# Self-attention scores for the first query tile: one 256-column matmul over both key halves, with the two partial sums joined on the vector engine

A Trainium2 kernel in raw Bass, reviewed for correctness before it was run.

## The reference

~~~python
import numpy as np
import jax
import jax.numpy as jnp
def _softmax(x, axis=-1):
    return jax.nn.softmax(x, axis=axis)
def _gelu(x):
    return jax.nn.gelu(x, approximate=True)
def _silu(x):
    return jax.nn.silu(x)
def _sigmoid(x):
    return jax.nn.sigmoid(x)
def _layernorm(x, axis=-1, eps=1e-05):
    m = jnp.mean(x, axis=axis, keepdims=True)
    v = jnp.var(x, axis=axis, keepdims=True)
    return (x - m) / jnp.sqrt(v + eps)
def _scatter_add(tgt, idx, src, axis=0):
    return tgt.at[idx].add(src)
def _segment_sum(src, seg, n):
    return jax.ops.segment_sum(src, seg, n)
kernel_name = 'mk_decoder_postln_d1_seqx_r4_81af96'
def setup_inputs(seed: int=0):
    np.random.seed(seed)
    _w = jnp.asarray
    def _rec_inputs():
        import jax
        import jax.numpy as jnp
        _rk = jax.random.key(seed)
        x = 7.22e-05 + 1 * jax.random.normal(jax.random.fold_in(_rk, 1), (4, 512, 512), jnp.float32)
        _lenS = 512 - jax.random.randint(jax.random.fold_in(_rk, 7), (4,), 0, max(1, 512 // 4) + 1, jnp.int32)
        _lenS2 = 512 - jax.random.randint(jax.random.fold_in(_rk, 8), (4,), 0, max(1, 512 // 4) + 1, jnp.int32)
        _ctx_2048P = jax.random.normal(jax.random.fold_in(_rk, 11), (4, 16, 512), jnp.float32)
        _ctx_2048c = jax.random.dirichlet(jax.random.fold_in(_rk, 511), 0.3 * jnp.ones((16,), jnp.float32), (4, 512))
        _ctx_2048t = jnp.einsum('bsk,bkd->bsd', _ctx_2048c, _ctx_2048P)
        _ctx_2048t = _ctx_2048t * jax.lax.rsqrt(jnp.mean(jnp.square(_ctx_2048t)) + 1e-12) * 0.953939
        ctx_2048 = 4.13588e-05 + 0.999923 * (_ctx_2048t + 0.3 * jax.random.normal(jax.random.fold_in(_rk, 611), (4, 512, 512), jnp.float32))
        return (x, ctx_2048)
    x, ctx_2048 = _rec_inputs()
    def _L0_attn_setup():
        import jax, jax.numpy as jnp
        import numpy as np
        key = jax.random.key(seed)
        ks = jax.random.split(key, 5)
        B, S, D = (1, 1024, 512)
        H, Dh = (16, 128)
        scale = 1.0 / np.sqrt(D).astype(np.float32)
        return {'x': jax.random.normal(ks[0], (B, S, D), dtype=jnp.float32), 'W_K': jax.random.normal(ks[1], (H, Dh, D), dtype=jnp.float32) * scale, 'W_Q': jax.random.normal(ks[2], (H, Dh, D), dtype=jnp.float32) * scale, 'W_V': jax.random.normal(ks[3], (H, Dh, D), dtype=jnp.float32) * scale, 'W_O': jax.random.normal(ks[4], (D, H * Dh), dtype=jnp.float32) * scale}
    _L0_attn_all = _L0_attn_setup()
    _L0_attn_in = {k: v for k, v in _L0_attn_all.items() if k in ('W_K', 'W_Q', 'W_V', 'W_O')}
    del _L0_attn_all
    def _L0_xattn_setup():
        import jax, jax.numpy as jnp
        import numpy as np
        N_HEAD = 8
        key = jax.random.key(seed)
        k1, k2, k3 = jax.random.split(key, 3)
        B, D, L = (4, 256, 512)
        q = jax.random.normal(k1, (B, D, L), dtype=jnp.float32)
        k = jax.random.normal(k2, (B, D, L), dtype=jnp.float32)
        v = jax.random.normal(k3, (B, D, L), dtype=jnp.float32)
        gamma = jnp.ones((), dtype=jnp.float32)
        return {'q': q, 'k': k, 'v': v, 'gamma': gamma}
    _L0_xattn_all = _L0_xattn_setup()
    _L0_xattn_in = {k: v for k, v in _L0_xattn_all.items() if k in ('gamma',)}
    del _L0_xattn_all
    def _L0_ffn_setup():
        import jax, jax.numpy as jnp
        import numpy as np
        EPS = 1e-08
        def rms_norm(x, eps=EPS):
            mean = jnp.mean(x, axis=-1, keepdims=True)
            var = jnp.var(x, axis=-1, keepdims=True)
            return (x - mean) / jnp.sqrt(var + eps)
        def activation_quant(x):
            s = 127.0 / jnp.max(jnp.abs(x), axis=-1, keepdims=True)
            return jnp.clip(jnp.round(s * x), -128, 127) / s
        def ternary_matmul(x, w):
            return jnp.matmul(x, jnp.sign(w).T)
        key = jax.random.key(seed)
        k0, k1, k2, k3 = jax.random.split(key, 4)
        B, S, D, H = (4, 512, 512, 2048)
        x = jax.random.normal(k0, (B, S, D), dtype=jnp.float32)
        W_g = jax.random.normal(k1, (H, D), dtype=jnp.float32) * 0.01
        W_u = jax.random.normal(k2, (H, D), dtype=jnp.float32) * 0.01
        W_d = jax.random.normal(k3, (D, H), dtype=jnp.float32) * 0.01
        return {'x': x, 'W_g': W_g, 'W_u': W_u, 'W_d': W_d}
    _L0_ffn_all = _L0_ffn_setup()
    _L0_ffn_in = {k: v for k, v in _L0_ffn_all.items() if k in ('W_g', 'W_u', 'W_d')}
    del _L0_ffn_all
    return {'x': x, 'ctx_2048': ctx_2048, 'L0_attn_W_K': _L0_attn_in['W_K'], 'L0_attn_W_Q': _L0_attn_in['W_Q'], 'L0_attn_W_V': _L0_attn_in['W_V'], 'L0_attn_W_O': _L0_attn_in['W_O'], 'L0_xattn_gamma': _L0_xattn_in['gamma'], 'L0_ffn_W_g': _L0_ffn_in['W_g'], 'L0_ffn_W_u': _L0_ffn_in['W_u'], 'L0_ffn_W_d': _L0_ffn_in['W_d']}
def reference(x, ctx_2048, L0_attn_W_K, L0_attn_W_Q, L0_attn_W_V, L0_attn_W_O, L0_xattn_gamma, L0_ffn_W_g, L0_ffn_W_u, L0_ffn_W_d):
    import jax
    import jax.numpy as jnp
    def _L0_attn_ref(x, W_K, W_Q, W_V, W_O):
        import jax, jax.numpy as jnp
        import numpy as np
        b, pos, d_model = x.shape
        d_head = W_K.shape[1]
        k = jnp.einsum('ihd,bpd->biph', W_K, x)
        q = jnp.einsum('ihd,bpd->biph', W_Q, x)
        v = jnp.einsum('ihd,bpd->biph', W_V, x)
        scores = jnp.einsum('biph,biqh->biqp', k, q)
        mask = jnp.tril(jnp.ones((pos, pos), dtype=x.dtype))
        masked = scores * mask - jnp.float32(10000000000.0) * (1.0 - mask)
        attn = jax.nn.softmax(masked / jnp.sqrt(jnp.float32(d_head)), axis=-1)
        z = jnp.einsum('biqp,biph->biqh', attn, v)
        z_flat = jnp.transpose(z, (0, 2, 1, 3)).reshape(b, pos, -1)
        out = jnp.einsum('df,bqf->bqd', W_O, z_flat)
        return out
    def _L0_xattn_ref(q, k, v, gamma):
        import jax, jax.numpy as jnp
        import numpy as np
        N_HEAD = 8
        B, Dq, Lq = q.shape
        Dv, Lk = (v.shape[-2], v.shape[-1])
        h = N_HEAD
        dq = Dq // h
        dv = Dv // h
        qh = q.reshape(B, h, dq, Lq)
        kh = k.reshape(B, h, dq, Lk)
        vh = v.reshape(B, h, dv, Lk)
        scale = 1.0 / jnp.sqrt(jnp.asarray(dq, dtype=q.dtype))
        qk = jnp.einsum('bhdq,bhdl->bhql', qh, kh) * scale
        sm = jax.nn.softmax(qk, axis=-1)
        ret = jnp.einsum('bhql,bhdl->bhdq', sm, vh)
        ret = ret.reshape(B, Dv, Lq)
        return gamma * ret
    def _L0_ffn_ref(x, W_g, W_u, W_d):
        import jax, jax.numpy as jnp
        import numpy as np
        EPS = 1e-08
        def rms_norm(x, eps=EPS):
            mean = jnp.mean(x, axis=-1, keepdims=True)
            var = jnp.var(x, axis=-1, keepdims=True)
            return (x - mean) / jnp.sqrt(var + eps)
        def activation_quant(x):
            s = 127.0 / jnp.max(jnp.abs(x), axis=-1, keepdims=True)
            return jnp.clip(jnp.round(s * x), -128, 127) / s
        def ternary_matmul(x, w):
            return jnp.matmul(x, jnp.sign(w).T)
        xq = activation_quant(rms_norm(x))
        g = jax.nn.silu(ternary_matmul(xq, W_g))
        u = ternary_matmul(xq, W_u)
        p = g * u
        return ternary_matmul(p, W_d)
    x = _layernorm(x + _L0_attn_ref(x, L0_attn_W_K, L0_attn_W_Q, L0_attn_W_V, L0_attn_W_O), axis=-1)
    x = _layernorm(x + _L0_xattn_ref(x, ctx_2048, ctx_2048, L0_xattn_gamma), axis=-1)
    x = _layernorm(x + _L0_ffn_ref(x, L0_ffn_W_g, L0_ffn_W_u, L0_ffn_W_d), axis=-1)
    return x
_drawn_inputs = setup_inputs
def setup_inputs(seed=0):
    import zlib
    import numpy as np
    out = dict(_drawn_inputs(seed))
    spreads = {}
    factors = {}
    for name, (base, spread) in spreads.items():
        noise = np.random.default_rng([zlib.crc32(name.encode()), seed]).standard_normal(out[name].shape)
        drawn = base * np.exp(spread * noise) if base else spread * noise
        out[name] = jnp.asarray(drawn.astype(out[name].dtype))
    for name, factor in factors.items():
        out[name] = (out[name] * factor).astype(out[name].dtype)
    return out
~~~

## The kernel before

This version passed the check below.

Parts that the change does not touch are left out, as marked.

~~~python
import math
from contextlib import ExitStack
from dataclasses import dataclass
import numpy as np
import concourse.bass as bass
from concourse import mybir
F32 = mybir.dt.float32
F32R = mybir.dt.float32r
BF16 = mybir.dt.bfloat16
ALU = mybir.AluOpType
ACT = mybir.ActivationFunctionType
AX = mybir.AxisListType
P = 128
B, S, D = 4, 512, 512
H, DH = 16, 128
XH, XD = 8, 64
HID = 2048
NT = S // P
NC = D // P
NHT = HID // P
SPLIT = ((0, 0), (0, 1), (1, 0))
SCALE = 1.0 / math.sqrt(DH)
XSCALE = 1.0 / math.sqrt(XD)
MASKED = -1.0e10
LN_EPS = 1e-5
FFN_EPS = 1e-8
ROUND = 1.5 * 2.0 ** 23
def chunk_of(x, c):
    return x.rearrange("p (n c) -> p c n", c=NC)[:, c, :]
class Norm:
    def __init__(self, ctx, nc, name):
        sb = lambda n, shape: ctx.enter_context(nc.sbuf_tensor(f"{name}_{n}", shape, F32))
# ... lines 33 to 36 left out
        sem = lambda n: ctx.enter_context(nc.semaphore(f"{name}_{n}"))
# ... lines 38 to 54 left out
class Plan:
    K = 1024
    def __init__(self, ctx, nc, kib):
        self.nc = nc
        self.slab = ctx.enter_context(nc.sbuf_tensor("plan", [P, kib * self.K // 4], F32))
# ... lines 60 to 63 left out
class Programs:
    sync: object
    gpsimd: object
    tensor: object
    scalar: object
    vector: object
class ContextRows:
    def __init__(self, ctx, nc, context, gamma):
        sb = lambda n, shape: ctx.enter_context(nc.sbuf_tensor(n, shape, F32))
        sem = lambda n: ctx.enter_context(nc.semaphore(n))
        self.context, self.gamma_in = context, gamma
        self.tiles = context.rearrange("b (t p) d -> p (b t) d", p=P)
        self.kept = nc.dram_tensor("context_halves", (B, S, 2, D), F32).ap()
# ... lines 77 to 109 left out
class Signs:
    def __init__(self, ctx, nc):
        sem = lambda n: ctx.enter_context(nc.semaphore(n))
        self.gu = [nc.dram_tensor(f"sign_{n}_kept", (P, NC, HID), BF16).ap() for n in ("g", "u")]
        self.d = nc.dram_tensor("sign_d_kept", (P, NHT * D), F32).ap()
# ... lines 115 to 117 left out
    def load_part(self, sp, n):
        c, half = n // 2, slice(n % 2 * HID // 2, (n % 2 + 1) * HID // 2)
        for out, x in ((self.gT, self.gu[0]), (self.uT, self.gu[1])):
            sp.dma_start(out[:, c, half], x[:, c, half]).then_inc(self.loaded, 16)
def norm_stats(nc, dve, k, norm, tiles, eps, n, first=False):
    if not first:
        wait_apart(dve, k, norm.done, n)
# ... lines 125 to 128 left out
def norm_var(nc, dve, k, norm, eps, n):
# ... lines 130 to 133 left out
    dve.wait_ge(norm.aggr_done, n + 1)
    nc.vector.tensor_scalar(norm.var[:], norm.mv[:, :, 1], eps, None, ALU.add).then_inc(norm.var_ready, 1)
def norm_apply(nc, dve, norm, tiles, outs, n, each=False):
    dve.wait_ge(norm.rstd_ready, n + 1)
    for t, x in enumerate(tiles):
# ... lines 139 to 149 left out
    if t == 0:
        dve.wait_ge(norm.rstd_ready, n + 1)
    last = nc.vector.tensor_scalar(out, x, norm.mv[:, t, 0:1], norm.rstd[:, t:t + 1], ALU.subtract, ALU.mult)
    if t == NT - 1:
        last.then_inc(norm.done, 1)
def norm_tiles(acc, b):
    return [acc[:, b * NT + t, :] for t in range(NT)]
def norm_gpsimd(nc, pool, norm, minus_half, n):
    pool.wait_ge(norm.var_ready, n + 1)
    nc.gpsimd.tensor_tensor(norm.rstd[:], norm.var[:], minus_half[:], ALU.pow).then_inc(norm.rstd_ready, 1)
def attention(nc, ctx, plan, banks, x_in, wk, wq, wv, wo, wg, wu, wd, acc, signs, rows, k, norm, cross):
    x_v = x_in.rearrange("b (t p) d -> p (b t) d", p=P)
    E, R = 4, 32
    AHEAD = 3
    ITEMS = H * B
    BEGIN = ["x0", "x1", "x2", "x3", "k0", "x4", "x5", "q0", "x6", "x7", "v0", "s0",
             "k1", "x8", "x9", "q1", "x10", "x11", "v1", "s1",
             "k2", "x12", "x13", "q2", "x14", "x15", "v2", "s2"]
    s_at = [sum(P * (u + 1) for u in range(t)) for t in range(NT)]
    NPAIR = P * NT * (NT + 1) // 2
    NPROB = NT * (NT + 1) // 2
    PCOLS, VCOLS = NPROB * R, NT * R
    SLAB = PCOLS + VCOLS
    p_at = [sum(NT - u for u in range(j)) for j in range(NT)]
    TURNS = ((0, 0, 1), (1, 0, 2), (2, 0, 2), (2, 2, 1), (3, 0, 2), (3, 2, 2))
    sb = lambda n, shape, dt=F32: ctx.enter_context(nc.sbuf_tensor(n, shape, dt))
    sem = lambda n: ctx.enter_context(nc.semaphore(n))
    halves_of = lambda n, kib, step, shape: [plan.at(f"{n}_{p}", kib + step * i, shape, F32R) for i, p in enumerate(("hi", "lo"))]
    raw = dict(zip(("wk", "wq", "wv", "wo"), rows.nat))
    xT = halves_of("xT", 0, 32, [P, NC, B * S])
    wT = {n: halves_of(f"{n}T", kib, 2, [P, D]) for n, kib in (("wk", 64), ("wq", 68), ("wv", 72), ("wo", 84))}
    w_turned = {n: plan.at(f"{n}_turned", 76 + 2 * i, [P, D]) for i, n in enumerate(raw)}
    kT = halves_of("kT", 88, 2, [P, S])
    qT = halves_of("qT", 92, 2, [P, S])
    zT = [halves_of("zT", 96, 2, [P, S]), halves_of("zT_last", 88, 2, [P, S])]
    probs = plan.at("probs", 100, [P, NPAIR])
    turned = plan.at("turned", 105, [P, E, SLAB])
    placed = [plan.at("placed", 112, [P, E, SLAB]), plan.at("placed_last", 76, [P, E, SLAB])]
    f_turned = plan.at("f_turned", 119, [P, D])
    sign_gu = [plan.at(f"sign_{n}", 121 + i, [P, NC, P], BF16) for i, n in enumerate("gu")]
    sign_d = plan.at("sign_d", 123, [P, D])
    halves = plan.at("ctx_halves", 125, [P, 2, D], F32R)
    pT = [halves_of(f"pT{i}", 129 + 10 * i, 5, [P, E, PCOLS]) for i in range(2)]
    v = [halves_of(f"v{i}", 149 + 4 * i, 2, [P, NT, E, R]) for i in range(2)]
    raw_ffn = rows.pair
    low = sb("neg_max", [P, B, NT])
    total = sb("prob_sum", [P, B, NT])
    recip = sb("prob_recip", [P, B, NT])
    scratch = [nc.dram_tensor(f"turned_scratch{i}", (P, E, SLAB), F32).ap() for i in range(2)]
    k_bank, q_bank, v_bank, z_bank = banks[0:4]
    s_bank = banks[4:8]
    FIRST = ITEMS - B
    Z_BANK = (z_bank, k_bank, z_bank, k_bank)
    X_BANK = {t: s_bank[t] if t < NT else (z_bank, s_bank[0], z_bank, s_bank[1])[t % NT] for t in range(B * NT)}
    x_loaded = [sem(f"x_loaded{t}") for t in range(B * NT)]
    w_loaded = {n: sem(f"{n}_loaded") for n in raw}
    w_turn = {n: sem(f"{n}_turn_done") for n in raw}
    w_hi = {n: sem(f"{n}_hi") for n in raw}
    w_lo = {n: sem(f"{n}_lo") for n in raw}
    f_loaded = {n: sem(f"{n}_loaded") for n in ("wg", "wu", "wd")}
    f_turn, signed, signs_kept = sem("ffn_turned"), sem("ffn_signed"), signs.kept
    xt_full, xt_hi, xt_lo = sem("xt_full"), sem("xt_hi"), sem("xt_lo")
    k_full, k_hi, k_lo = sem("k_full"), sem("k_hi"), sem("k_lo")
    q_full, q_hi, q_lo = sem("q_full"), sem("q_hi"), sem("q_lo")
    v_full, v_turn = sem("v_full"), sem("v_turned")
    scores_full, logits_ready, exp_done = sem("scores_full"), sem("logits_ready"), sem("exp_done")
    p_turn, written, landed = sem("probs_turned"), sem("turned_written"), sem("turned_landed")
    recip_ready = sem("recip_ready")
    pv_hi, p_lo, v_lo = sem("probs_values_hi"), sem("probs_lo"), sem("values_lo")
    z_full, z_hi, z_lo = sem("z_full"), sem("z_hi"), sem("z_lo")
    o_full, o_added = sem("o_full"), sem("o_added")
    def landed_probs(i):
        return placed[i][:, :, 0:PCOLS]
    def landed_values(i):
        return placed[i][:, :, PCOLS:SLAB].rearrange("p a (j s) -> p j a s", j=NT)
    def load_projection(eng, name, w, h):
        w_h = w[bass.ds(h, 1), :, :].rearrange("o (a s) (e j) -> e s (o a) j", s=R, e=E)
        for e in range(E):
            eng.dma_start(raw[name][e * R:(e + 1) * R, :].rearrange("s (a j) -> s a j", a=E),
                          w_h[e]).then_inc(w_loaded[name], 16)
    def load_output(eng, h):
        for e in range(E):
            eng.dma_start(raw["wo"][e * R:(e + 1) * R, :].rearrange("s (g r) -> s g r", r=R),
                          wo[:, bass.ds(h * DH + e * R, R)].rearrange("(g s) r -> s g r", s=R)).then_inc(w_loaded["wo"], 16)
    def load_gate_up(eng, name, h):
        w, slot = {"wg": (wg, 0), "wu": (wu, 1)}[name]
        w_h = w[bass.ds(h * P, P), :].rearrange("(a s) (e j) -> e s a j", s=R, e=E)
        for e in range(E):
            eng.dma_start(raw_ffn[e * R:(e + 1) * R, slot, :].rearrange("s (a j) -> s a j", a=E),
                          w_h[e]).then_inc(f_loaded[name], 16)
    def load_down(eng, h):
        for e in range(E):
            eng.dma_start(raw_ffn[e * R:(e + 1) * R, 0, :].rearrange("s (g r) -> s g r", r=R),
                          wd[:, bass.ds(h * P + e * R, R)].rearrange("(g s) r -> s g r", s=R)).then_inc(f_loaded["wd"], 16)
    def sync(sp):
        def exchange(i, par, loads=None, landing=0):
            sp.wait_ge(p_turn, i + 1)
            sp.dma_start(scratch[par], turned[:]).then_inc(written, 16)
            if loads:
                loads()
# ... lines 250 to 254 left out
            elif i > 0:
                sp.wait_ge(p_lo, min(i, FIRST + 2))
            for c in range(E):
                sp.dma_start(placed[landing][c * R:(c + 1) * R, :, :],
# ... lines 259 to 317 left out
        with sp.Fori(0, H - 2) as h:
            for b in range(B):
                step(h, b, True)
        for b in range(B):
            step(H - 2, b, False)
        loads(H - 1, 0, False)
        exchange(FIRST + 2, 0, lambda: loads(H - 1, 1, False), landing=1)
        loads(H - 1, 2, False)
        exchange(FIRST + 3, 1)
        keep_signs(H - 1, 0)
# ... lines 328 to 363 left out
                weight_lo("wk", h + 2)
                weight_lo("wo", h + 1)
            if b == 1:
                weight_lo("wv", h + 2)
            halves_lo(h * B + b + 1, (b + 1) % 2)
            if b == 0:
                weight_lo("wq", h + 2)
            if b == 3:
                rows.split(nc, pool, halves, k, h)
        with pool.Fori(0, H - 1) as h:
            for b in range(B):
                step(h, b)
        weight_lo("wo", H)
        halves_lo(FIRST + 1, 1)
        pool.wait_ge(v_full, ITEMS)
        cross.clear_values(pool)
        halves_lo(FIRST + 2, 0, 1)
        norm_gpsimd(nc, pool, norm, k.minus_half, 0)
        halves_lo(FIRST + 3, 1)
        rows.split(nc, pool, halves, k, H - 1)
        pool.wait_ge(rows.split_done, H + 1)
        cross.begin_gpsimd(pool)
    def tensor(pe):
        def project(name, b, bank, full):
            w = wT[name]
            n = 0
            for wp, xp in SPLIT:
                for c in range(NC):
                    n += 1
                    last = nc.tensor.matmul(bank[:], w[wp][:, c * P:(c + 1) * P], xT[xp][:, c, b * S:(b + 1) * S],
                                            start=(n == 1), stop=(n == 3 * NC))
            last.then_inc(full, 1)
        def scores():
            for t in range(NT):
                for n, (qp, kp) in enumerate(SPLIT):
                    last = nc.tensor.matmul(s_bank[t][:, 0:(t + 1) * P], qT[qp][:, t * P:(t + 1) * P],
                                            kT[kp][:, 0:(t + 1) * P], start=(n == 0), stop=(n == 2))
                last.then_inc(scores_full, 1)
        def values_product(i, b, bank):
            if not isinstance(i, int):
                pe.wait_ge(z_lo, i + 1)
            elif i > FIRST + 1:
                pe.wait_ge(z_lo, i)
            else:
                pe.wait_ge(z_lo, FIRST + 1)
            pe.wait_ge(v_lo, i + 1)
            pe.wait_ge(p_lo, i + 1)
            n = 0
            for j in range(NT):
                for vp, pp in SPLIT:
                    n += 1
                    last_mm = nc.tensor.matmul(bank[:, j * P:S].rearrange("p (t a s) -> p t a s", a=E, s=R),
                                               v[b % 2][vp][:, j].rearrange("p a s -> p (a s)"),
                                               pT[b % 2][pp][:].rearrange("p a (n s) -> p n a s", s=R)[:, p_at[j]:p_at[j] + NT - j],
                                               start=(n == 1), stop=(n == 3 * NT))
            last_mm.then_inc(z_full, 1)
        def output_product(i, second=0):
            pe.wait_ge(z_lo, i + 2)
            for t in range(NT):
                if isinstance(i, int) and i > FIRST:
                    pe.wait_ge(o_added, (i - 1) * NT + (t + 1))
                for n, (zp, wp) in enumerate(SPLIT):
                    last_mm = nc.tensor.matmul(s_bank[t][:], zT[second][zp][:, t * P:(t + 1) * P], wT["wo"][wp][:],
                                               start=(n == 0), stop=(n == 2))
                last_mm.then_inc(o_full, 1)
        pe.wait_ge(k.ready, 1)
        for name in BEGIN:
            what, n = name[0], int(name[1:])
            if what == "x":
# ... lines 433 to 439 left out
                for c in range(NC):
                    last = nc.tensor.transpose(X_BANK[n][:, c * P:(c + 1) * P], chunk_of(acc[:, n, :], c), k.ident[:])
                last.then_inc(xt_full, 1)
            elif what == "s":
# ... lines 444 to 513 left out
    def scalar(act):
# ... lines 515 to 520 left out
        def exps(i, par):
            for t in range(NT):
                cols = slice(s_at[t], s_at[t] + (t + 1) * P)
                act.wait_ge(logits_ready, i * NT + (t + 1))
                nc.scalar.activation(probs[:, cols], probs[:, cols], ACT.Exp, bias=low[:, par, t:t + 1], scale=-1.0,
                                     accum_out=total[:, par, t:t + 1]).then_inc(exp_done, 1)
        def halves_hi(i, par, landing=0):
# ... lines 528 to 542 left out
        for name in BEGIN:
# ... lines 544 to 554 left out
            elif what == "k":
                act.wait_ge(k_full, n + 1)
                hi(kT[0][:], k_bank, k_hi)
            elif what == "q":
                act.wait_ge(q_full, n + 1)
                hi(qT[0][:], q_bank, q_hi)
            elif what == "s" and n < 2:
                exps(n, n)
                if n == 1:
                    halves_hi(0, 0)
        def step(h, b):
            i = h * B + b
            exps(i + 2, (b + 2) % B)
            act.wait_ge(k_full, i + AHEAD + 1)
            hi(kT[0][:], k_bank, k_hi)
            if b == 0:
                weight_hi("wk", h + 2)
# ... lines 572 to 579 left out
            act.wait_ge(q_full, i + AHEAD + 1)
            hi(qT[0][:], q_bank, q_hi)
            if b == 0:
                weight_hi("wq", h + 2)
# ... lines 584 to 592 left out
        act.wait_ge(k_full, ITEMS)
        hi(kT[0][:], k_bank, k_hi)
        weight_hi("wo", H)
        halves_hi(FIRST + 1, 1)
        act.wait_ge(q_full, ITEMS)
        hi(qT[0][:], q_bank, q_hi)
        sign(H - 1, 0)
        exps(FIRST + 3, 3)
        z_hi_of(0)
        halves_hi(FIRST + 2, 0, 1)
        z_hi_of(1)
        sign(H - 1, 1)
        sign(H - 1, 2)
        z_hi_of(2)
        halves_hi(FIRST + 3, 1)
        for pair in range(2):
            cross.values_hi(act, pair)
        cross.first_queries_hi(act)
        for pair in range(2, 4):
            cross.values_hi(act, pair)
        z_hi_of(3)
        cross.begin_scalar(act)
    def vector(dve):
        def lo(parts, bank, hi_done, n, done):
            dve.wait_ge(hi_done, n)
            nc.vector.tensor_tensor(parts[1][:], bank[:], parts[0][:].bitcast(F32), ALU.subtract).then_inc(done, 1)
        def turn_views(out, x, chunked):
            if not chunked:
                return out, x
            return out.rearrange("p (a c s) -> p a c s", a=E, c=NC), x.rearrange("p (a r c) -> p a c r", a=E, c=NC)
        def turn_weight(name, n):
            if not isinstance(n, int) or n > 1:
                dve.wait_ge(w_lo[name], n - 1)
            dve.wait_ge(w_loaded[name], n * (16 * E))
            nc.vector.transpose(*turn_views(w_turned[name][:], raw[name][:], name != "wo")).then_inc(w_turn[name], 1)
        def turn_ffn(name, h, m):
            dve.wait_ge(signed, h * 3 + m + 1)
            dve.wait_ge(f_loaded[name], h * (16 * E) + 16 * E)
            nc.vector.transpose(*turn_views(f_turned[:], raw_ffn[:, m % 2, :], m < 2)).then_inc(f_turn, 1)
        def rows_of_scores(i, par):
            for t in range(NT):
                wait_apart(dve, k, scores_full, i * NT + (t + 1))
                n = (t + 1) * P
                nc.vector.tensor_tensor_reduce(
                    out=probs[:, s_at[t]:s_at[t] + n], in0=s_bank[t][:, 0:n],
                    in1=k.mask[:, S - n:S], scale=-SCALE, scalar=3.0e38, op0=ALU.add, op1=ALU.min,
                    accum_out=low[:, par, t:t + 1]).then_inc(logits_ready, 1)
        def turn_probs(i, par):
            for t, j, n in TURNS:
                dve.wait_ge(exp_done, i * NT + (t + 1))
                at = s_at[t] + j * P
                first = p_at[j] + t - j
                step = p_at[j + 1] - 1 - p_at[j] if n == 2 else 1
                last = nc.vector.transpose(
                    turned[:, :, 0:PCOLS].rearrange("p c (n s) -> p n c s", s=R)[:, first:first + step * (n - 1) + 1:step],
                    probs[:, at:at + n * P].rearrange("p (n c r) -> p n c r", c=E, r=R))
            last.then_inc(p_turn, 1)
        def turn_v(i, par):
            dve.wait_ge(v_full, i + 1)
            if not isinstance(i, int) or i > 0:
                dve.wait_ge(written, i * 16)
            nc.vector.transpose(turned[:, :, PCOLS:SLAB].rearrange("p c (j s) -> p j c s", j=NT),
                                v_bank[:].rearrange("p (j c r) -> p j c r", c=E, r=R)).then_inc(v_turn, 1)
        dve.wait_ge(k.ready, 1)
        start_at_one(nc, k, z_lo, signed, signs_kept, f_turn, rows.split_done)
        for name in BEGIN:
            what, n = name[0], int(name[1:])
            if what == "x":
                if n == 1:
                    turn_weight("wk", 1)
                if n == 3:
                    turn_weight("wq", 1)
                if n == 4:
                    turn_weight("wv", 1)
                if n == 8:
                    turn_weight("wo", 1)
                dve.wait_ge(xt_hi, n + 1)
                cols = slice(n * P, (n + 1) * P)
                nc.vector.tensor_tensor(xT[1][:, :, cols], X_BANK[n][:].rearrange("p (c n) -> p c n", n=P),
                                        xT[0][:, :, cols].bitcast(F32), ALU.subtract).then_inc(xt_lo, 1)
            elif what == "k":
                lo(kT, k_bank, k_hi, n + 1, k_lo)
            elif what == "q":
                if n > 0:
                    turn_probs(n - 1, (n - 1) % 2)
                lo(qT, q_bank, q_hi, n + 1, q_lo)
            elif what == "v":
                turn_v(n, n % 2)
            elif what == "s":
                rows_of_scores(n, n)
        def add_outputs(i, b):
# ... lines 684 to 686 left out
            for t in range(NT):
                dve.wait_ge(o_full, i * NT + (t + 1))
                nc.vector.scalar_tensor_tensor(out=acc[:, b * NT + t, :], in0=s_bank[t][:], scalar=recip[:, b, t:t + 1],
                                               in1=acc[:, b * NT + t, :], op0=ALU.mult, op1=ALU.add).then_inc(o_added, 1)
        def step(h, b):
            i = h * B + b
            if b < 3:
                turn_weight(("wk", "wv", "wo")[b], h + 2)
            turn_probs(i + 2, b % 2)
            lo(kT, k_bank, k_hi, i + AHEAD + 1, k_lo)
            lo(zT[0], z_bank, z_hi, i + 1, z_lo)
            if b == 0:
                turn_weight("wq", h + 2)
            if b == 3:
                turn_ffn("wd", h, 2)
            lo(qT, q_bank, q_hi, i + AHEAD + 1, q_lo)
            add_outputs(i, b)
            if b in (1, 2):
# ... lines 705 to 712 left out
        turn_probs(FIRST + 2, 0)
        lo(kT, k_bank, k_hi, ITEMS, k_lo)
        lo(qT, q_bank, q_hi, ITEMS, q_lo)
        turn_ffn("wg", H - 1, 0)
        turn_v(FIRST + 3, 1)
# ... lines 718 to 724 left out
        dve.wait_ge(o_added, (FIRST + 1) * NT)
        norm_stats(nc, dve, k, norm, norm_tiles(acc, 0), LN_EPS, 0, first=True)
        add_outputs(FIRST + 1, 1)
        z_lo_of(2)
# ... lines 729 to 740 left out
        cross.begin_vector(dve)
    return Programs(sync, gpsimd, tensor, scalar, vector)
@dataclass
class CrossBegin:
# ... lines 745 to 768 left out
def cross_attention(nc, ctx, plan, bank, acc, source, norm1, quant, signs, k):
    S_AHEAD, PT_AHEAD = 10, NT - 2
    NORM1_STATS, NORM1_VAR = (17, 21, 25, 29), 30
    nat, nat_loaded = source.nat, source.nat_loaded
    ITEMS, UNITS = B * XH, B * XH * NT
    PAIRS = XH // 2
    sb = lambda n, shape, dt=F32: ctx.enter_context(nc.sbuf_tensor(n, shape, dt))
    sem = lambda n: ctx.enter_context(nc.semaphore(n))
    probs = [plan.at(f"xprobs{i}", 8 * i, [P, NT, S]) for i in range(4)]
    val = [plan.at(f"val_{p}", 32 + 16 * i, [P, NT, PAIRS, 4, XD], F32R) for i, p in enumerate(("hi", "lo"))]
    cp = [plan.at(f"cp{i}", 64 + 4 * i, [P, 2, D], F32R) for i in range(2)]
# ... lines 780 to 791 left out
    vt_full, vt_hi, vt_lo = sem("xvt_full"), sem("xvt_hi"), sem("xvt_lo")
    scores_full, max_ready, exp_done = sem("xscores_full"), sem("xmax_ready"), sem("xexp_done")
    recip_ready, probs_ready = sem("xrecip_ready"), sem("xprobs_ready")
    pt_full, pt_hi, pt_lo = sem("xpt_full"), sem("xpt_hi"), sem("xpt_lo")
    z_full, z_scaled, z_added = sem("xz_full"), sem("xz_scaled"), sem("xz_added")
    BEGIN_BANKS = (bank[1], bank[2], bank[3], bank[0])
# ... lines 798 to 801 left out
    QUANT_FROM = B - 2
    GAP = 2 * NT + 1
    NQ_AT, AMAX_AT = GAP + NT, 2 * (GAP + NT)
    LEVELS_AT = AMAX_AT + NT
    SCALE_AT = LEVELS_AT + 1
    ROUND_AT, TURN_AT = SCALE_AT + NT, SCALE_AT + 2 * NT
# ... lines 808 to 834 left out
    def begin_sync(sp):
# ... lines 836 to 838 left out
        for h in (2, 3):
            sp.wait_ge(scores_full, (h - 1) * NT)
            load_item(sp, 0, h)
            load_queries(sp, 0, h)
    def sync(sp):
        def step(b, h):
            m = b * XH + h
            if exists(m + 4, ITEMS):
                nb, nh = ahead(b, h, 4)
                wait_apart(sp, k, scores_full, m * NT + 3 * NT)
                load_item(sp, nb, nh)
                load_queries(sp, nb, nh)
# ... lines 851 to 868 left out
    def normalise(pool, m, q):
        wait_apart(pool, k, recip_ready, m + 1)
        for t in range(NT):
            nc.gpsimd.tensor_scalar(probs[q][:, t, :], probs[q][:, t, :], recip[:, q, t:t + 1], 1.0,
                                    ALU.mult, ALU.mult).then_inc(probs_ready, 1)
    def begin_gpsimd(pool):
# ... lines 875 to 879 left out
    def gpsimd(pool):
        def step(b, h):
# ... lines 882 to 893 left out
            if pair_ends(b, h):
                wait_apart(pool, k, z_scaled, b * PAIRS + (h // 2 + 3))
                tile = tile_of(b, h // 2)
                nc.gpsimd.tensor_tensor(tile, z_gamma[:], tile, ALU.add).then_inc(z_added, 1)
            if normalises(b) and h == XH - 1:
                norm_gpsimd(nc, pool, norm1, k.minus_half, b + 2)
                pool.wait_ge(norm1.rstd_ready, b + 3)
        batches(pool, step)
    def transpose_pair(pe, b, pair):
        to = value_bank(b, pair)[:]
        pe.wait_ge(nat_loaded[pair], b * 16 + 32)
        for j in range(NT):
            last = nc.tensor.transpose(to[:, j * P:(j + 1) * P], nat[pair][:, j * P:(j + 1) * P], k.ident[:])
        last.then_inc(vt_full, 1)
    def transpose_values(pe, pair):
# ... lines 909 to 911 left out
    def scores_tile(pe, b, h, t, v):
# ... lines 913 to 922 left out
        for p in range(2):
            last = nc.tensor.matmul(bank_of(v)[:], xs[h % 2][:, t * P:(t + 1) * P], cp[h % 2][:, p, :],
                                    start=(p == 0), stop=(p == 1))
        last.then_inc(scores_full, 1)
    def scores(pe, v):
        if v < 2:
            pe.wait_ge(vt_lo, v + 3)
        scores_tile(pe, 0, v // NT, v % NT, v)
    def turn_probs(pe, u, jt, q):
        if jt == 0:
            pe.wait_ge(probs_ready, u + NT)
        for t in range(NT):
            lt = nc.tensor.transpose(pt_bank[jt][:, t * P:(t + 1) * P], probs[q][:, t, jt * P:(jt + 1) * P], k.ident[:])
        lt.then_inc(pt_full, 1)
    def begin_tensor(pe):
# ... lines 938 to 941 left out
        pe.wait_ge(zeroed, 1)
    def tensor(pe):
        def step(b, h):
            m = b * XH + h
            par, pair = h % 2, h // 2
            for j in range(NT):
# ... lines 948 to 962 left out
                for n, (vp, pp) in enumerate(SPLIT):
                    lt = nc.tensor.matmul(z_bank[pair % 2][:], val[vp][:, j, pair, 2 * par:2 * par + 2, :].rearrange("p a d -> p (a d)"),
                                          pT[pp][:, j, :], start=(par == 0 and j == 0 and n == 0),
                                          stop=(par == 1 and j == NT - 1 and n == 2))
# ... lines 967 to 991 left out
    def exp_tile(act, v, q, t):
        act.wait_ge(max_ready, v + 1)
        nc.scalar.activation(probs[q][:, t, :], bank_of(v)[:], ACT.Exp, bias=negmax[:, q, t:t + 1],
                             accum_out=total[:, q, t:t + 1]).then_inc(exp_done, 1)
    def turned_hi(act, u, jt):
# ... lines 997 to 1007 left out
    def scalar(act):
        def step(b, h):
# ... lines 1010 to 1023 left out
            if pair_ends(b, h):
                act.wait_ge(z_full, b * PAIRS + (h // 2 + 1))
                act.wait_ge(z_added, b * PAIRS + (h // 2 + 1))
                nc.scalar.activation(z_gamma[:], z_bank[h // 2 % 2][:], ACT.Copy, scale=source.gamma[:, 0:1]).then_inc(z_scaled, 1)
        batches(act, step)
    def pair_lo(dve, b, pair):
# ... lines 1030 to 1044 left out
    def tile_max(dve, v, q, t):
        dve.wait_ge(scores_full, v + 1)
        nc.vector.tensor_reduce(negmax[:, q, t:t + 1], bank_of(v)[:], AX.X, ALU.max, negate=True).then_inc(max_ready, 1)
    def row_max(dve, v):
        tile_max(dve, v, v // NT, v % NT)
# ... lines 1050 to 1081 left out
    def vector(dve):
        def beside(b, u):
# ... lines 1084 to 1090 left out
            if v % NT == 2:
                return
            n = v // NT * (NT - 1) + min(v % NT, 2)
            if n == 0:
                dve.wait_ge(z_added, PAIRS + 1)
# ... lines 1096 to 1137 left out
        nc.vector.scalar_tensor_tensor(out=tile, in0=z_bank[(PAIRS - 1) % 2][:], scalar=source.gamma[:, 0:1], in1=tile,
                                       op0=ALU.mult, op1=ALU.add).then_inc(z_added, 1)
    begin = CrossBegin(cp, begin_sync, clear_values, apply_norm, begin_gpsimd, transpose_values, scores, begin_tensor,
                       values_hi, first_queries_hi, begin_scalar, values_lo, first_queries_lo, row_max, begin_vector)
    end = CrossEnd(exp_done, UNITS, pt_full, z_scaled, z_added, B * PAIRS, lambda h: ((B - 1) * XH + h + 1) * NT)
    return Programs(sync, gpsimd, tensor, scalar, vector), begin, end
class Quantiser:
    E, R = 4, 32
    def __init__(self, ctx, nc, plan, acc, k, norm2, norm_q):
        sb = lambda n, shape, dt=F32: ctx.enter_context(nc.sbuf_tensor(n, shape, dt))
        sem = lambda n: ctx.enter_context(nc.semaphore(n))
# ... lines 1149 to 1159 left out
        self.x_scratch = nc.dram_tensor("x_turned_scratch", (P, self.E, NC * NT * self.R), BF16).ap()
        self.step_scratch = nc.dram_tensor("steps_scratch", (P, self.R), F32).ap()
# ... lines 1162 to 1182 left out
    def tile_amax(self, dve, b, t):
        if t == 0:
            dve.wait_ge(self.norm_q.done, b + 1)
        last = self.nc.vector.tensor_reduce(self.amax[:, t:t + 1], self.xhat[:, t, :], AX.X, ALU.max, apply_absolute_value=True)
        if t == NT - 1:
            last.then_inc(self.amax_ready, 1)
# ... lines 1189 to 1196 left out
    def scale_tile(self, dve, b, t):
# ... lines 1198 to 1201 left out
        last = self.nc.vector.tensor_scalar(self.scaled[:, t, :], self.xhat[:, t, :], self.per_unit[:, t:t + 1], ROUND,
                                            ALU.mult, ALU.add)
        if t == NT - 1:
            last.then_inc(self.scaled_ready, 1)
    def round_tile(self, dve, b, t):
        if t == 0:
            dve.wait_ge(self.scaled_ready, b + 1)
        last = self.nc.vector.tensor_scalar(self.xq[:, t, :], self.scaled[:, t, :], ROUND, 127.0, ALU.subtract, ALU.min)
        if t == NT - 1:
            last.then_inc(self.xq_ready, 1)
# ... lines 1212 to 1234 left out
def ffn(nc, ctx, plan, bank, acc, signs, out, quant, k, norm3, end):
    out_v = out.rearrange("b (t p) d -> p (b t) d", p=P)
    gT, uT = signs.gT, signs.uT
    E, R = quant.E, quant.R
    TILES = B * NHT
    SETS = 5
    AHEAD_FROM = TILES - 8
    sem = lambda n: ctx.enter_context(nc.semaphore(n))
# ... lines 1243 to 1253 left out
    shift = ctx.enter_context(nc.sbuf_tensor("norm3_shift", [P, NT], F32))
# ... lines 1255 to 1304 left out
    def tensor(pe):
        def gate_up(n):
# ... lines 1307 to 1317 left out
            for w, to in ((gT, g_bank[n % 2]), (uT, u_bank[n % 2])):
                for c in range(NC):
                    last = nc.tensor.matmul(to[:].rearrange("p (a x) -> p a x", a=E), w[:, c, t * P:(t + 1) * P],
                                            quant.xqT[b % 2][:, :, c, :], start=(c == 0), stop=(c == NC - 1))
            last.then_inc(gu_full, 1)
        def down_part(n, y):
# ... lines 1324 to 1329 left out
            for p in range(2):
                last = nc.tensor.matmul(y_bank[y][:], pT[n % SETS][p][:, y * P:(y + 1) * P], wdT[:, t * D:(t + 1) * D],
                                        start=(t == 0 and p == 0), stop=(t == NHT - 1 and p == 1))
            if t == NHT - 1:
# ... lines 1334 to 1349 left out
        LAST = TILES - 1
# ... lines 1351 to 1358 left out
    def scalar(act):
# ... lines 1360 to 1366 left out
        for t in range(NT):
            x = quant.tiles_of(B - 1)[t]
            act.wait_ge(shifted, t + 1)
            nc.scalar.activation(x, x, ACT.Identity, bias=shift[:, t:t + 1], scale=norm3.rstd[:, t:t + 1]).then_inc(norm3.done, 1)
    def vector(dve):
        def product(n):
# ... lines 1373 to 1377 left out
        def add_outputs(b):
            tiles = quant.tiles_of(b)
            for t in range(NT):
                dve.wait_ge(y_full, b * NT + t + 1)
                nc.vector.scalar_tensor_tensor(out=tiles[t], in0=y_bank[t][:], scalar=quant.steps[b % 2][:, t:t + 1],
                                               in1=tiles[t], op0=ALU.mult, op1=ALU.add).then_inc(y_added, 1)
        def last_output(t):
            x = quant.tiles_of(B - 1)[t]
            dve.wait_ge(y_full, (B - 1) * NT + t + 1)
            nc.vector.scalar_tensor_tensor(out=x, in0=y_bank[t][:], scalar=quant.steps[(B - 1) % 2][:, t:t + 1],
                                           in1=x, op0=ALU.mult, op1=ALU.add).then_inc(y_added, 1)
            if t == 0:
                dve.wait_ge(norm3.done, B - 1)
# ... lines 1391 to 1394 left out
            dve.wait_ge(norm3.aggr_done, B - 1 + t + 1)
            nc.vector.tensor_scalar(norm3.var[:, t:t + 1], norm3.mv[:, t, 1:2], LN_EPS, None, ALU.add).then_inc(norm3.var_ready, 1)
        def normed_tiles(step, norm, eps, b, t):
            if t == 0:
# ... lines 1399 to 1456 left out
        for t in range(NT):
            last_output(t)
    return Programs(sync, gpsimd, tensor, scalar, vector)
class Constants:
    def __init__(self, ctx, nc):
        sb = lambda n, shape, dt=F32: ctx.enter_context(nc.sbuf_tensor(n, shape, dt))
        self.ident = sb("ident", [P, P])
        self.ones = sb("ones", [P, P])
        self.mask = sb("mask", [P, S])
        self.minus_half = sb("minus_half", [P, NT])
        self.wait_value = {}
        self.unused = sb("unused", [P, 16])
        self.started = 0
        self.cleared = ctx.enter_context(nc.semaphore("consts_cleared"))
        self.ready = ctx.enter_context(nc.semaphore("consts_ready"))
def make_constants(nc, pool, k):
    for x, value in ((k.ident, 0.0), (k.mask, 0.0), (k.ones, 1.0), (k.minus_half, -0.5)):
        last = nc.gpsimd.memset(x[:], value)
    last.then_inc(k.cleared, 1)
    pool.wait_ge(k.cleared, 1)
    nc.gpsimd.affine_select(out=k.ident[:], in_=k.ident[:], compare_op=ALU.not_equal, fill=1.0, base=0,
                            pattern=[[-1, P]], channel_multiplier=1)
    tri = k.mask[:, S - P:S]
    nc.gpsimd.affine_select(out=tri, in_=tri, compare_op=ALU.is_ge, fill=MASKED, base=0,
                            pattern=[[-1, P]], channel_multiplier=1).then_inc(k.ready, 1)
def decoder_layer(nc, x, context, wk, wq, wv, wo, gamma, wg, wu, wd, out):
    with ExitStack() as ctx:
        acc = ctx.enter_context(nc.sbuf_tensor("acc", [P, B * NT, D], F32))
# ... lines 1485 to 1491 left out
        bank = [ctx.enter_context(nc.psum_tensor(f"bank{i}", [P, 512], F32)) for i in range(8)]
# ... lines 1493 to 1495 left out
        with nc.Block() as block:
# ... lines 1497 to 1502 left out
            def _(pool):
                self_attention.gpsimd(pool)
                cross.gpsimd(pool)
                feed_forward.gpsimd(pool)
            @block.tensor
            def _(pe):
                self_attention.tensor(pe)
                cross.tensor(pe)
                feed_forward.tensor(pe)
            @block.scalar
            def _(act):
# ... lines 1514 to 1521 left out
_INS = ["x", "ctx_2048", "L0_attn_W_K", "L0_attn_W_Q", "L0_attn_W_V", "L0_attn_W_O", "L0_xattn_gamma",
        "L0_ffn_W_g", "L0_ffn_W_u", "L0_ffn_W_d"]
def kernel(**inputs):
    import concourse.bacc as _bacc
    from concourse.bass_utils import run_bass_kernel_spmd as _run
    nc = _bacc.Bacc("TRN2", target_bir_lowering=False, num_devices=1)
    arrays, args = {}, []
    for name in _INS:
# ... lines 1530 to 1533 left out
        args.append(nc.dram_tensor(f"in_{name}_dram", a.shape, mybir.dt.from_np(a.dtype), kind="ExternalInput").ap())
    out = nc.dram_tensor("out_dram", (B, S, D), F32, kind="ExternalOutput").ap()
# ... lines 1536 to 1539 left out
~~~

## The change

For query tile 0, the three 128-column score matmuls become two. The first streams the high and low key halves together as 256 columns through a joint view `kT_both`, so `q_hi` is used once as stationary operand. The second adds `q_lo * k_hi` onto the first 128 columns. The vector engine then adds the `q_hi * k_lo` columns to the causal mask in the `probs` slot, and the existing fused scale-and-min takes that sum in place of the mask.

~~~diff
--- before.py
+++ after.py
@@ -179,8 +179,9 @@
     xT = halves_of("xT", 0, 32, [P, NC, B * S])
     wT = {n: halves_of(f"{n}T", kib, 2, [P, D]) for n, kib in (("wk", 64), ("wq", 68), ("wv", 72), ("wo", 84))}
     w_turned = {n: plan.at(f"{n}_turned", 76 + 2 * i, [P, D]) for i, n in enumerate(raw)}
     kT = halves_of("kT", 88, 2, [P, S])
+    kT_both = plan.at("kT_both", 88, [P, 2, S], F32R)
     qT = halves_of("qT", 92, 2, [P, S])
     zT = [halves_of("zT", 96, 2, [P, S]), halves_of("zT_last", 88, 2, [P, S])]
     probs = plan.at("probs", 100, [P, NPAIR])
     turned = plan.at("turned", 105, [P, E, SLAB])
@@ -212,8 +213,9 @@
     k_full, k_hi, k_lo = sem("k_full"), sem("k_hi"), sem("k_lo")
     q_full, q_hi, q_lo = sem("q_full"), sem("q_hi"), sem("q_lo")
     v_full, v_turn = sem("v_full"), sem("v_turned")
     scores_full, logits_ready, exp_done = sem("scores_full"), sem("logits_ready"), sem("exp_done")
+    masked = sem("first_masked")
     p_turn, written, landed = sem("probs_turned"), sem("turned_written"), sem("turned_landed")
     recip_ready = sem("recip_ready")
     pv_hi, p_lo, v_lo = sem("probs_values_hi"), sem("probs_lo"), sem("values_lo")
     z_full, z_hi, z_lo = sem("z_full"), sem("z_hi"), sem("z_lo")
@@ -393,9 +395,12 @@
                     last = nc.tensor.matmul(bank[:], w[wp][:, c * P:(c + 1) * P], xT[xp][:, c, b * S:(b + 1) * S],
                                             start=(n == 1), stop=(n == 3 * NC))
             last.then_inc(full, 1)
         def scores():
-            for t in range(NT):
+            nc.tensor.matmul(s_bank[0][:, 0:2 * P].rearrange("p (k n) -> p k n", k=2), qT[0][:, 0:P], kT_both[:, :, 0:P],
+                             start=True, stop=False)
+            nc.tensor.matmul(s_bank[0][:, 0:P], qT[1][:, 0:P], kT[0][:, 0:P], start=False, stop=True).then_inc(scores_full, 1)
+            for t in range(1, NT):
                 for n, (qp, kp) in enumerate(SPLIT):
                     last = nc.tensor.matmul(s_bank[t][:, 0:(t + 1) * P], qT[qp][:, t * P:(t + 1) * P],
                                             kT[kp][:, 0:(t + 1) * P], start=(n == 0), stop=(n == 2))
                 last.then_inc(scores_full, 1)
@@ -632,11 +637,16 @@
         def rows_of_scores(i, par):
             for t in range(NT):
                 wait_apart(dve, k, scores_full, i * NT + (t + 1))
                 n = (t + 1) * P
+                rest = k.mask[:, S - n:S]
+                if t == 0:
+                    rest = probs[:, s_at[0]:s_at[0] + P]
+                    nc.vector.tensor_tensor(rest, s_bank[0][:, P:2 * P], k.mask[:, S - P:S], ALU.add).then_inc(masked, 1)
+                    wait_apart(dve, k, masked, i + 1)
                 nc.vector.tensor_tensor_reduce(
                     out=probs[:, s_at[t]:s_at[t] + n], in0=s_bank[t][:, 0:n],
-                    in1=k.mask[:, S - n:S], scale=-SCALE, scalar=3.0e38, op0=ALU.add, op1=ALU.min,
+                    in1=rest, scale=-SCALE, scalar=3.0e38, op0=ALU.add, op1=ALU.min,
                     accum_out=low[:, par, t:t + 1]).then_inc(logits_ready, 1)
         def turn_probs(i, par):
             for t, j, n in TURNS:
                 dve.wait_ge(exp_done, i * NT + (t + 1))
~~~

## The check

The check is the build for the chip, then a run in the instruction-level simulator with its race detector on. The run must end, and the outputs must be finite and agree with the reference within bounds. The ways it can end:

A. it passes
B. a data race: two accesses to the same memory (SBUF, PSUM or DRAM) that nothing orders, a PSUM bank conflict among them
C. a semaphore race: a wait that different increments can meet, or an increment or clear that is not ordered with a wait and can change what the wait sees
D. deadlock or hang: instructions wait on each other for ever, whether the build finds the cycle, the simulator stops, or the run times out
E. NaN or inf turns up in an output or on the way
F. wrong values: finite, but they differ from the reference by more than the check allows
G. a read of memory that was never written or still holds another tile's data, or an access out of bounds
H. the build refuses the kernel: no space, an operand or instruction that the hardware rules do not allow, or a check of the builder such as low-precision accumulation
I. the chip stops the program with an error

## The review, before the run

**Joint key view.** `kT` places `hi` at 88 KiB and `lo` at 90 KiB, each `[P, 512]` of four bytes, so 2 KiB. `kT_both` is `[P, 2, S]` at 88 KiB with a row step of 512 elements, also 2 KiB. Index 0 is exactly `hi` and index 1 exactly `lo`. The dtype is F32R for all of them. Overlapping plan entries already exist (`zT_last` also sits at 88).

**Shapes.** The moving operand `kT_both[:, :, 0:P]` is `[128, 2, 128]`. The output `s_bank[0][:, 0:2 * P]` is viewed as `p k n` with k=2, so the shapes agree. It is 256 columns in one bank, under the 512 limit.

**PSUM accumulation.** The first matmul has `start=True`: it clears the bank's written-bits and sets columns 0:256. The second has `start=False` on 0:128, where the bits are set, so it adds. Columns 128:256 keep `q_hi*k_lo`. Their group never sees `stop=True` on those columns. `values_product` in the passing version does the same: its first matmul covers `0:S`, its stop falls on `3*P:S`, and the whole bank is read. The Trainium skill's PSUM page says `last_mm` has no observable effect.

**Order of operands to PE.** `scores()` held no waits before, and its second and third matmuls read `kT[1]` and `qT[1]`. Its callers therefore already wait for all four halves. Reading `lo` one matmul sooner needs nothing new. The next key write by ACT waits on `k_full`, which PE raises after these matmuls.

**PSUM bank between PE and DVE.** `scores_full` is raised by the second matmul, and PE finishes in order. DVE waits for `i * NT + 1` before its first read. One increment per tile remains, four per item. The new read of columns `P:2 * P` comes before the reduce that raises `logits_ready`, and the reduce waits for that read to complete. Anything that orders a later write of `s_bank[0]` after the reduce also orders it after the new read. `output_product` and the x transposes already use the full bank, so widening from 128 to 256 columns meets no new tenant.

**`probs` slot.** `rest` is `probs[:, 0:128]`. Its earlier readers are the tile-0 reduce, the exps and `turn_probs` of the previous item. `turn_probs` waits on `exp_done` for every tile and precedes this call in DVE order. The new write stands where the reduce's write stood, behind the same `scores_full` wait. ACT touches the slot only after `logits_ready`, which still belongs to the reduce.

**Same-engine read after write.** The Trainium skill's VectorE page says program order alone does not protect this. The code raises `masked` on the add and calls `wait_apart(dve, k, masked, i + 1)` before the reduce. One increment per item, with items in order 0, 1, 2 from `BEGIN` and then `i + AHEAD`, gives the values 1 to 64. The waits are 1 to 64, with no other incrementer. The producer precedes the wait on the same queue, so there is no deadlock.

**In-place reduce.** `out` and `in1` are identical addresses. `scalar_tensor_tensor` on `acc` already works this way. Each DVE instruction has one PSUM input.

**Numerics.** The result is `(qh*kh + ql*kh) + (qh*kl + mask)`. For visible keys the mask is 0, so only the summation order changes. For hidden keys -1e10 absorbs the rest, and the exponential is 0 as before. The tri mask slice `S - P:S` is unchanged.

**Least trust.** The bodies of `Plan.at` and `wait_apart` are not shown. If an alias handle were treated as an unwritten F32R source, the build could object. The semaphore total also grows by one. The hidden call of `rows_of_scores` must run once per item, which the `logits_ready` counts already require.

A 89%, B 3%, C 1%, D 1%, E 0.5%, F 2%, G 0.5%, H 2.5%, I 0.5%

Forecast: A

## The result

The version read memory that it had not written, or went out of bounds.

~~~text
RuntimeError: Attempt to read data for sbuf tensor kT_both_88 (id: 82) accessed memory that's potentially conflicting with
  - kT_hi_86 (line 62, 
~~~

## The repair

A later version passed the same check. Against the failing version:

~~~diff
--- before.py
+++ after.py
@@ -173,20 +173,20 @@
     p_at = [sum(NT - u for u in range(j)) for j in range(NT)]
     TURNS = ((0, 0, 1), (1, 0, 2), (2, 0, 2), (2, 2, 1), (3, 0, 2), (3, 2, 2))
     sb = lambda n, shape, dt=F32: ctx.enter_context(nc.sbuf_tensor(n, shape, dt))
     sem = lambda n: ctx.enter_context(nc.semaphore(n))
     halves_of = lambda n, kib, step, shape: [plan.at(f"{n}_{p}", kib + step * i, shape, F32R) for i, p in enumerate(("hi", "lo"))]
     raw = dict(zip(("wk", "wq", "wv", "wo"), rows.nat))
     xT = halves_of("xT", 0, 32, [P, NC, B * S])
     wT = {n: halves_of(f"{n}T", kib, 2, [P, D]) for n, kib in (("wk", 64), ("wq", 68), ("wv", 72), ("wo", 84))}
     w_turned = {n: plan.at(f"{n}_turned", 76 + 2 * i, [P, D]) for i, n in enumerate(raw)}
-    kT = halves_of("kT", 88, 2, [P, S])
-    kT_both = plan.at("kT_both", 88, [P, 2, S], F32R)
+    kT_both = plan.at("kT", 88, [P, 2, S], F32R)
+    kT = [kT_both[:, i, :] for i in range(2)]
     qT = halves_of("qT", 92, 2, [P, S])
     zT = [halves_of("zT", 96, 2, [P, S]), halves_of("zT_last", 88, 2, [P, S])]
     probs = plan.at("probs", 100, [P, NPAIR])
     turned = plan.at("turned", 105, [P, E, SLAB])
     placed = [plan.at("placed", 112, [P, E, SLAB]), plan.at("placed_last", 76, [P, E, SLAB])]
     f_turned = plan.at("f_turned", 119, [P, D])
     sign_gu = [plan.at(f"sign_{n}", 121 + i, [P, NC, P], BF16) for i, n in enumerate("gu")]
     sign_d = plan.at("sign_d", 123, [P, D])
     halves = plan.at("ctx_halves", 125, [P, 2, D], F32R)
~~~

## Why

The fault is that bytes are written through one pair of tensor handles and read through a third. `kT = halves_of("kT", 88, 2, [P, S])` makes `kT_hi` at 88 KiB and `kT_lo` at 90 KiB. The change adds `kT_both = plan.at("kT_both", 88, [P, 2, S], F32R)`, another named tensor over the same 4 KiB per partition.

Every visible write of the keys goes through the first two. ACT writes the high half with `hi(kT[0][:], k_bank, k_hi)`. DVE writes the low half in `lo(kT, k_bank, k_hi, n + 1, k_lo)`, whose output is `parts[1][:]`. No visible line has `kT_both` as its output.

Its only visible read is the moving operand `kT_both[:, :, 0:P]` of the first matmul in `scores()`. In `BEGIN`, "s0" is the first score entry and follows "k0" and "q0". By that first read, `kT_hi` and `kT_lo` have been written and `kT_both` has not. The checker sees a read of `kT_both_88 (id: 82)` over bytes that it ascribes to another tensor, and the message names `kT_hi_86`.

Addresses and layout are not the problem. Each half is 512 four-byte elements, 2 KiB. Index 0 of `kT_both` is the high half and index 1 the low half, so the matmul would have fetched the intended bytes.

Overlap alone is not what the tool refuses. The passing version already placed `zT_last` at 88 over the keys. What is new is reading, under one name, data that was stored under another.

The repair replaces the two declarations. `kT_both = plan.at("kT", 88, [P, 2, S], F32R)` is now the only tensor declared for the keys, and `kT = [kT_both[:, i, :] for i in range(2)]` makes the halves slices of it. The writes through `kT[0]` and `kT[1]` are then writes of the tensor that the matmul reads. Addresses, instructions and waits stay the same. In that sense the repair corrects the declaration, so that the checker's record of writer and reader matches the data flow; it moves no data differently. The plan name also became "kT"; whether the name matters was not tried.

The repair leaves the 256-column matmul, the unstopped columns 128:256, the `masked` semaphore and the in-place reduce untouched. The later version passed with them, so none of them caused this failure.

Not settled: the message is cut off, so whether it also listed `kT_lo` is unknown. The part shown does not name the reading instruction; that comes from `kT_both` having one visible use. The tool's exact rule, by last writer or by some other record, is not shown. A declaration that keeps `halves_of` and tells the checker of the alias in another way was not run.

## On a chip

By the code, no harm is to be expected from this fault on a chip. `kT_both` covers exactly the addresses of the two halves, PE had already read both halves in the same `scores()` call before the change, and the repair changes no address or wait. This rests on the code and on the repaired version passing the simulator; no chip run is shown.

## The review in hindsight

The step that went wrong is: "Overlapping plan entries already exist (`zT_last` also sits at 88)." It took one kind of overlap as leave for another. `zT_last` is a pair of its own that uses the space after the keys; `kT_both` exists only to read what `kT[0]` and `kT[1]` wrote. Searching the visible lines for a write to `kT_both` finds none, and the review records no such search.

The address arithmetic was right but answered whether the bytes match, not whether the checker accepts the reader.

The closing paragraph came close: "If an alias handle were treated as an unwritten F32R source, the build could object." That is nearly the cause, yet it was left open, assigned to a build refusal at 2.5%, and G got 0.5%. The code also held the repair's pattern: each `cp` tensor and `halves` is declared as one `[P, 2, D]` tensor, and the score matmul of the cross-attention takes `cp[h % 2][:, p, :]` as a slice. The departure from that pattern deserved weight.

The other steps, on accumulation, `masked`, the `probs` slot and the in-place reduce, are borne out by the repaired version, which keeps those lines and passes.

## What to carry to other kernels

When a change adds a second named tensor over bytes that already have one, list the writes and reads under each name. A name that is read but never written can be refused by the checker even when every address is right. Overlap in which each tensor is filled and read under its own name is no precedent for reading through an alias. To use parts both separately and jointly, declare the joint tensor once and make the parts slices of it, as the repair does.
